# A change to a kernel

A Trainium2 kernel in raw Bass. Each change is traced through the code before it is run; then its result is given, and at the end why.

## The inputs

From the reference program:

~~~python
kernel_name = 'mk_decoder_preln_d1_seqx_r4_f2b62f'
~~~

The reference program's inputs, by name, type and shape:

~~~text
x: float32 [16, 128, 512]
ctx_2048: float32 [16, 128, 512]
mask_BxS2_ik0: int32 [16, 128]
L0_attn_time_maa_x: float32 [1, 1, 512]
L0_attn_time_maa_w: float32 [1, 1, 512]
L0_attn_time_maa_k: float32 [1, 1, 512]
L0_attn_time_maa_v: float32 [1, 1, 512]
L0_attn_time_maa_r: float32 [1, 1, 512]
L0_attn_time_maa_g: float32 [1, 1, 512]
L0_attn_time_maa_w1: float32 [512, 160]
L0_attn_time_maa_w2: float32 [5, 32, 512]
L0_attn_time_decay: float32 [1, 1, 512]
L0_attn_time_decay_w1: float32 [512, 64]
L0_attn_time_decay_w2: float32 [64, 512]
L0_attn_time_faaaa: float32 [8, 64]
L0_attn_W_r: float32 [512, 512]
L0_attn_W_k: float32 [512, 512]
L0_attn_W_v: float32 [512, 512]
L0_attn_W_g: float32 [512, 512]
L0_attn_W_o: float32 [512, 512]
L0_attn_ln_gamma: float32 [512]
L0_attn_ln_beta: float32 [512]
L0_xattn_Wq: float32 [512, 512]
L0_xattn_bq: float32 [512]
L0_xattn_Wk: float32 [512, 512]
L0_xattn_bk: float32 [512]
L0_xattn_Wv: float32 [512, 512]
L0_xattn_bv: float32 [512]
L0_xattn_Wo: float32 [512, 512]
L0_xattn_bo: float32 [512]
L0_xattn_ln_gamma: float32 [512]
L0_xattn_ln_beta: float32 [512]
L0_xattn_residual_scale: float32 []
L0_ffn_w1: float32 [2048, 512]
L0_ffn_b1: float32 [2048]
L0_ffn_w2: float32 [512, 2048]
L0_ffn_b2: float32 [512]
~~~

## The kernel

This version passes the check below. Parts that the changes do not touch are left out, as marked.

~~~python
from contextlib import ExitStack
import numpy as np
import concourse.bass as bass
from concourse import mybir
F32 = mybir.dt.float32
F32R = mybir.dt.float32r
BF16 = mybir.dt.bfloat16
I32 = mybir.dt.int32
I16 = mybir.dt.int16
ALU = mybir.AluOpType
ACT = mybir.ActivationFunctionType
AX_X = mybir.AxisListType.X
B, T, C = 16, 128, 512
P = 128
NC = C // P
PAIRS = B // 2
H, N = 8, 64
D_MIX, D_DECAY = 32, 64
MIX_ROWS = 3 * D_MIX + 2
# ... lines 20 to 23 left out
HALF = T // 2
# ... lines 25 to 49 left out
def rwkv_parts(nc, a, x_out, persist, space, psum, ctx, late, semaphores):
# ... lines 51 to 58 left out
    A = sb("A", [P, 2, 2, 2, NC, HALF])
# ... lines 60 to 63 left out
    S = sb("S", [P, NC, 2 * T])
# ... lines 65 to 67 left out
    masks = sb("masks", [P, len(LEVELS) + 1, HALF // 2], I32)
# ... lines 69 to 73 left out
    sm = sb("sm", [P, 3, 2 * H])
# ... lines 75 to 90 left out
    w1 = sb("w1", [P, NC, 5 * D_MIX])
    wd1 = sb("wd1", [P, NC, D_DECAY])
    wch = sb("wch", [P, FF // 4])
    xf = [sb(f"xf{s}", [P, NC, 2 * T]) for s in range(2)]
# ... lines 95 to 101 left out
    X0, X1 = psum["X0"], psum["X1"]
# ... lines 103 to 123 left out
    a1_done = sem("a1_done")
# ... lines 125 to 145 left out
    g_ready, k_ready, v_ready, r_ready = (sem(f"{n}_ready") for n in "gkvr")
# ... lines 147 to 181 left out
    within, across = A[:, 0, :, :, :, :], A[0:HALF, 1, :, :, :, :]
    K_flat = K[:, :, :].rearrange("p s n -> p (s n)")
    ysq = squares[:, :, :].rearrange("p g t -> p (g t)").rearrange("p (b c) -> p b c", b=2)
    dg = L[:, 2 * C - HALF // 2:2 * C - HALF // 2 + 2 * H]
# ... lines 186 to 206 left out
    def half_rows(side):
        return slice(HALF * side, HALF * side + HALF)
    def right_tokens(par, g, side, i):
        return R[head_rows(par), g, half_rows(side)].rearrange("p (n two m) -> p n two m", two=2, m=LEVELS[i])[:, :, 1, :]
    def level_ps(i):
        return (L, X2)[i % 2][:, :].rearrange("p (a b k t) -> p a b k t", a=2, b=2, k=NC)[:, :, :, :, 0:HALF // 2]
# ... lines 213 to 225 left out
    def sync(sp, x, ffn, done):
# ... lines 227 to 230 left out
        sp.dma_start(w1[:, :, :], a["w1"].rearrange("(k p) f -> p k f", p=P)).then_inc(cload, 16)
# ... lines 232 to 242 left out
        def load_part(p, part):
            if p > 0 or part > 0:
                sp.wait_ge(wch_used, 4 * p + part)
            sp.dma_start(wch[:, :], a["wff"][p, :, FF // 4 * part:FF // 4 * (part + 1)]).then_inc(wch_in, 16)
# ... lines 247 to 271 left out
            if p is not None:
                if p == 0:
                    sp.wait_ge(w2_lo, 3)
                    sp.dma_start(chunks(stage["g"]), weights_v["g"]).then_inc(wload["g"], 16)
                load_part(p, 0)
                if p == 0:
                    sp.wait_ge(wsplit_lo, 1)
                    sp.dma_start(chunks(stage["v"]), weights_v["v"]).then_inc(wload["v"], 16)
                load_part(p, 1)
            if q == 0:
                sp.wait_ge(wsplit_lo, 3)
                sp.dma_start(chunks(stage["o"]), weights_v["o"]).then_inc(wload["o"], 16)
            if p is not None:
                load_part(p, 2)
            if r is not None:
                sp.wait_ge(zl_ready, r + 1)
                sp.dma_start(y[:, :, :], x_v[r]).then_inc(xr_in, 16)
            if p is not None:
                load_part(p, 3)
        run(step)
        sp.wait_ge(x1_ready, PAIRS)
        sp.dma_start(o_v[PAIRS - 1], y[:, :, :]).then_inc(x1_out, 16)
        x["early"](2)
        sp.wait_ge(x1_out, 16 * PAIRS)
        sp.wait_ge(o_done, PAIRS)
        x["run"](ffn, done)
    def gpsimd(pool, x, ffn):
        def step(n, p, q, r):
            if r is not None:
                pool.wait_ge(y_var, r + 1)
                pool.tensor_tensor(sm[:, 2, :], sm[:, 1, :], mhalf[:, 0:2 * H], ALU.pow).then_inc(y_rstd, 1)
            if n is not None:
                pool.wait_ge(var_eps, n + 1)
                pool.tensor_tensor(rsf[:, :], vef[:, :], mhalf[:, 0:2], ALU.pow).then_inc(rstd, 1)
            if n == 0:
                pool.wait_ge(w2_in, 3 * 16)
                for w in "kr":
                    pool.dma_start(chunks(stage[w]), weights_v[w]).then_inc(wload[w], 16)
            if q == 0:
                pool.wait_ge(wsplit_lo, 5)
                pool.memset(A_flat, 0.0).then_inc(zeroed, 1)
            if last_projections(p, q):
                x["rstd"](0)
            if last_levels(q, r):
                x["rstd"](1)
        pool.wait_ge(mhalf_in, 16)
        run(step)
        x["run"](ffn)
    def scalar(act, x, ffn):
        def split_weight(n):
            act.wait_ge(wload[n], 16)
            act.activation(W[n][0][:, :, :], chunks(stage[n]), ACT.Copy).then_inc(wsplit_hi, 1)
        def high_v(part):
            act.wait_ge(v_centred, part + 1)
            act.activation(W["v"][0][:, 2 * part:2 * part + 2, :], chunks_2((X2, L)[part]), ACT.Copy).then_inc((v_hi, wsplit_hi)[part], 1)
        def abs_sum(p, part):
            act.wait_ge(wch_in, 64 * p + 16 * (part + 1))
            at = 4 * p + part
            act.activation(wch[:, :], wch[:, :], ACT.Abs, accum_out=persist["abs_sum"][:, at:at + 1]).then_inc(wch_used, 1)
        def stack_rows(j, at):
            act.activation(stack[at:at + D_MIX, j, :], a4[D_MIX * j:D_MIX * j + D_MIX, :], ACT.Copy).then_inc(stacked, 1)
        def stack_first(p):
            act.wait_ge(a_done, p + 1)
            if p > 0:
                act.wait_ge(m_done, 5 * p)
                act.wait_ge(g_stacked, 3 * p)
            act.activation(a4[:, :], X1[:, 0:2 * T], ACT.Tanh).then_inc(a_tanh, 1)
            act.wait_ge(a_tanh, 5 * p + 1)
            stack_rows(0, 0)
# ... lines 341 to 346 stand in the diff
                               X0[D_MIX * quarter:D_MIX * quarter + D_MIX, C:C + HALF], ACT.Tanh).then_inc(a_tanh, 1)
        def stack_second(p):
            for j in range(1, 4):
                stack_rows(j, 2 * D_MIX)
        def stack_last(p):
            act.wait_ge(a_tanh, 5 * (p + 1))
            for at in (0, 2 * D_MIX):
                act.activation(stack[at:at + D_MIX, 4, :], a5[0:D_MIX, :], ACT.Copy).then_inc(g_stacked, 1)
        def hi(p, j):
            n = "wkvgr"[j]
            act.wait_ge(xf_ready, 5 * p + j + 1)
            if p > 0:
                act.wait_ge({"k": k_done, "v": v_done, "g": g_done, "r": r_done}[n], p)
            if n == "r":
                if p > 1:
                    act.wait_ge(o_done, p - 1)
            act.activation(half[n][0][:, :, :], xf[(j + 1) % 2][:, :, :], ACT.Copy).then_inc(hi_ready, 1)
        def accept_wide(r, i):
            act.wait_ge(level_half, 2 * (STEPS * r + i + 1))
            if i == STEPS - 1:
                for b in range(2):
                    act.activation(across[:, :, b, :, :], last_level_ps()[half_rows(b), :, :, :], ACT.Copy).then_inc(A_wide, 1)
                return
            act.wait_ge(diag_ready, r + 1)
            m = LEVELS[i]
            for side in range(2):
                rows = slice(HALF * side, HALF * side + m)
                out = within[rows, :, :, :, m:HALF].rearrange("p a b k m -> p (a b k) m")
                got = level_ps(i)[rows, :, :, :, :].rearrange("p a b k m -> p (a b k) m")
                act.activation(out, got, ACT.Copy).then_inc(A_wide, 1)
        def step(n, p, q, r):
            first = p == 0
            f, s_, t_ = p is not None, q is not None, r is not None
            if t_:
                act.wait_ge(bonus_turned, r + 1)
                act.activation(turned_bonus[:, :], X0[:, C:C + 2 * T], ACT.Copy).then_inc(bonus_out, 1)
            if s_:
                hi(q, 4)
            if last_levels(q, r):
                x["high_ctx"](0)
                x["high_x"](0)
                act.wait_ge(v_done, PAIRS)
                x["split_weight"]("v")
                act.wait_ge(g_done, PAIRS)
                x["split_weight"]("o")
            if f:
                act.wait_ge(xn_turned, p + 1)
                if p > 0:
                    act.wait_ge(xf_ready, 5 * p)
                else:
                    act.wait_ge(zeroed, 1)
                act.activation(xn_now(), X1[:, :].rearrange("p (g t) -> p g t", t=T), ACT.Copy).then_inc(xnT_ready, 1)
                if first:
                    act.wait_ge(w2_in, 3 * 16)
                    for raw, j0, j1 in w2_pieces:
                        act.activation(w2s[:, j0:j1, :].rearrange("d j c -> d (j c)"), raw[0:MIX_ROWS, 0:C * (j1 - j0)], ACT.Copy).then_inc(w2_hi, 1)
                elif q > 0:
                    abs_sum(p, 0)
            if q == 0:
                high_v(0)
            if s_:
                act.wait_ge(k_done, q + 1)
                if q == 0:
                    act.wait_ge(wsplit_lo, 2)
                elif q > 1:
                    act.wait_ge(level_half, 2 * STEPS * (q - 1))
                    act.wait_ge(K_up, 12 * (q - 1))
                act.activation(K[:, q % 2, :], X0[:, :], ACT.Copy).then_inc(k_ready, 1)
            if q == 0:
                high_v(1)
# ... lines 417 to 422 stand in the diff
                    x["bias_q"](0)
                accept_wide(r, 6)
            if f:
                stack_second(p)
                stack_last(p)
                if first:
                    split_weight("k")
                    abs_sum(p, 0)
            if s_:
                act.wait_ge(r_done, q + 1)
                if q > 0:
                    act.wait_ge(level_half, 2 * STEPS * q)
                act.activation(R[:, :, :].rearrange("p g t -> p (g t)"), X1[:, :], ACT.Copy).then_inc(r_ready, 1)
            if f:
                act.wait_ge(wd1_done, p + 1)
                if p > 1:
                    act.wait_ge(wd2_done, p - 1)
                act.activation(aw[p % 2][:, :], L[:, 0:T], ACT.Tanh).then_inc(aw_ready, 1)
                if not first:
                    abs_sum(p, 1)
            if last_projections(p, q):
                act.wait_ge(k_done, PAIRS)
                x["split_weight"]("q")
            if t_:
                act.wait_ge(y_done, r + 1)
                act.activation(ysq, X2[:, :].rearrange("p (b c) -> p b c", b=2), ACT.Square).then_inc(y_squared, 1)
                if r > 0:
                    act.wait_ge(x1_out, 16 * r)
                act.activation(y[:, :, :].rearrange("p b c -> p (b c)"), X2[:, :], ACT.Copy).then_inc(y_ready, 1)
            if f:
                hi(p, 1)
                if first:
                    abs_sum(p, 1)
            if q == 0:
                split_weight("g")
            if last_projections(p, q):
                x["split_weight"]("k")
            if last_levels(q, r):
                x["bias_k"](0)
                x["normalize"](1)
            if s_:
                act.wait_ge(wd2_done, q + 1)
                if q == 0:
                    act.wait_ge(cload_late, 9 * 16)
                else:
                    act.wait_ge(R_up, 12 * q)
                    act.wait_ge(K_up, 12 * q)
                    act.wait_ge(D_up, 5 * q)
                for k in range(NC):
                    act.activation(D[:, 2 * T * k:2 * T * (k + 1)].rearrange("p (b t) -> p b t", b=2),
                                   L[:, :].rearrange("p (b k t) -> p k b t", b=2, k=NC)[:, k, :, :], ACT.Exp,
                                   bias=tdec[:, k:k + 1]).then_inc(ew_ready, 1)
                act.wait_ge(ew_ready, NC * (q + 1))
                act.activation(D[:, 0:2 * NC * T], D[:, 0:2 * NC * T], ACT.Exp, scale=-1.0).then_inc(decay_ready, 1)
            if q == 0:
                split_weight("o")
            if s_:
                act.wait_ge(v_done, q + 1)
                if q > 0:
                    act.wait_ge(y_done, q)
                act.activation(V[:, :, :].rearrange("p b c -> p (b c)"), X0[:, :], ACT.Copy).then_inc(v_ready, 1)
            if t_:
                act.wait_ge(y_turned, r + 1)
                if r == 0:
                    act.wait_ge(setup, 5)
                else:
                    act.wait_ge(zl_ready, r)
                for k in range(NC):
                    act.activation(z[:, k, :], X2[:, 2 * T * k:2 * T * (k + 1)], ACT.Identity,
                                   bias=beta[:, k:k + 1], scale=gamma[:, k:k + 1]).then_inc(z_affine, 1)
            if last_projections(p, q):
                x["normalize"](0)
            if t_:
                act.wait_ge(z_gated, r + 1)
                act.wait_ge(r_done, min(r + 2, PAIRS))
                if r > 0:
                    act.wait_ge(o_done, r)
                act.activation(half["r"][0][:, :, :], z, ACT.Copy).then_inc(zh_ready, 1)
            if f:
                hi(p, 2)
            if s_:
                act.wait_ge(g_done, q + 1)
                if q > 0:
                    act.wait_ge(z_gated, q)
                act.activation(S[:, :, :].rearrange("p k t -> p (k t)"), X0[:, :], ACT.Tanh, scale=0.5).then_inc(g_tanh, 1)
            if f:
                hi(p, 3)
                abs_sum(p, 2)
            if n is not None:
                act.wait_ge(shifted, n + 1)
                for b in range(2):
                    act.activation(xt[:, b, :], xt[:, b, :], ACT.Identity, bias=shf[:, b:b + 1], scale=rsf[:, b:b + 1]).then_inc(xn_ready, 1)
            if f:
                abs_sum(p, 3)
            if first:
                split_weight("r")
            if last_levels(q, r):
                x["high_x"](1)
                x["copy_v"](0)
                x["high_ctx"](1)
                x["bias_high"]()
        run(step)
        x["run"](ffn)
    def tensor(pe, x, ffn):
        def turn(out, in_):
            return pe.transpose(out, in_, ident[:, :])
        def keep_busy(ps, count):
            for _ in range(count):
                pe.matmul(ps[:, 0:T], ident[:, :], ident[:, :], start=True, stop=True)
        def mix(p, j, ps):
            if j == 0:
                if p == 0:
                    pe.wait_ge(w2_lo, 3)
                    pe.wait_ge(ones_ready, 1)
                pe.wait_ge(a_tanh, 5 * (p + 1))
                pe.wait_ge(stacked, 8 * p + 2)
                pe.wait_ge(a_lo, 4 * p + 1)
            elif j == 1:
                pe.wait_ge(stacked, 8 * p + 6)
                pe.wait_ge(a_lo, 4 * p + 2)
            elif j == 2:
                pe.wait_ge(stacked, 8 * (p + 1))
                pe.wait_ge(a_lo, 4 * (p + 1))
            elif j == 3:
                pe.wait_ge(g_stacked, 3 * (p + 1))
            at = (0, 1, 2, 4, 3)[j]
# ... lines 549 to 554 stand in the diff
                mm = product(pe, ps[:, 2 * T * m:2 * T * (m + 1)],
                             (W[n][0][:, k, P * m:P * m + P], W[n][1][:, k, P * m:P * m + P]),
                             (xh[:, k, :], xl[:, k, :]), k == 0, k == NC - 1)
            return mm
        def token_major(n, xs, ps, b):
            xh, xl = xs
            for k in range(NC):
                mm = product(pe, ps[:, C * b:C * b + C],
                             (xh[:, k, T * b:T * b + T], xl[:, k, T * b:T * b + T]),
                             (W[n][0][:, k, :], W[n][1][:, k, :]), k == 0, k == NC - 1)
            return mm
        def centre_v(part):
            ps = (X2, L)[part]
            for k in range(NC // 2):
                for c in range(NC):
                    at = P * (2 * part + k)
                    mm = pe.matmul(ps[:, C * k + P * c:C * k + P * c + P], chunks(stage["v"])[:, c, at:at + P], centring[:, :], start=True, stop=True)
            mm.then_inc(v_centred, 1)
        def within_rows(b, side, h, first, last):
            rows = half_rows(side)
            return pe.matmul(X2[rows, C * b + N * h:C * b + N * h + N], within[rows, h % 2, b, h // 2, :],
                             V[rows, b, N * h:N * h + N], start=first, stop=last, skip_group_check=True)
        def across_rows(b, h, first, last):
            return pe.matmul(X2[half_rows(1), C * b + N * h:C * b + N * h + N], across[:, h % 2, b, h // 2, :],
                             V[half_rows(0), b, N * h:N * h + N], start=first, stop=last, skip_group_check=True)
        def values(part):
            for h in range(H):
                if part == 0:
# ... lines 583 to 593 stand in the diff
                pe.wait_ge(k_ready, r + 1)
                pe.wait_ge(r_ready, r + 1)
            if i == 0:
                pe.wait_ge(ew_ready, NC * (r + 1))
                if r > 0:
                    pe.wait_ge(A_wide, 4 * r)
            elif i == 1:
                if r > 0:
                    pe.wait_ge(x1_ready, r)
            else:
                pe.wait_ge(A_part, 5 * r + i - 1)
            ps = level_ps(i)
            for part in range(2):
                if i > 0:
                    pe.wait_ge(R_up, 12 * r + 2 * i - 1 + part)
                    pe.wait_ge(K_up, 12 * r + 2 * i - 1 + part)
                for k in range(NC // 2 * part, NC // 2 * (part + 1)):
                    for b in range(2):
                        g = 2 * k + b
                        if i == STEPS - 1:
                            for par in range(2):
                                mm = pe.matmul(last_level_ps()[half_rows(b), par, k, :], K[head_rows(par), r % 2, T * g:T * g + HALF],
                                               R[head_rows(par), g, half_rows(1)], start=True, stop=True)
                            continue
                        for side in range(2):
                            for par in range(2):
                                at = T * g + HALF * side
                                mm = pe.matmul(ps[half_rows(side), par, b, k, :], K[head_rows(par), r % 2, at:at + HALF],
                                               right_tokens(par, g, side, i), start=True, stop=True)
                mm.then_inc(level_half, 1)
        def step(n, p, q, r):
            f, s_, t_ = p is not None, q is not None, r is not None
            if t_:
                if r == 0:
                    pe.wait_ge(setup, 5)
                if r == 0:
                    keep_busy(X2, 10)
                pe.wait_ge(rk_ready, r + 1)
                pe.wait_ge(g_ready, r + 1)
                for k in range(NC):
                    mm = pe.matmul(X0[XD * k:XD * k + XD, C:C + 2 * T], usel[:, k, :], PY[:, k, :], start=True, stop=True)
                mm.then_inc(bonus_turned, 1)
            def first_k():
                if q == 0:
                    pe.wait_ge(wsplit_lo, 1)
                else:
                    pe.wait_ge(g_ready, q)
                pe.wait_ge(lo_ready, 4 * q + 1)
                pe.wait_ge(mix_ready, 5 * q + 3)
                channel_major("k", X0, 0)
            if q == 0:
                first_k()
                channel_major("k", X0, 1)
                channel_major("k", X0, 2)
                channel_major("k", X0, 3).then_inc(k_done, 1)
            if f:
                if p == 0:
                    keep_busy(X2, 8)
                pe.wait_ge(xn_ready, 2 * (p + 1))
                if p > 0:
                    pe.wait_ge(mix_ready, 5 * p)
                for k in range(NC):
                    for b in range(2):
                        mm = turn(X1[:, (2 * k + b) * T:(2 * k + b + 1) * T], xt[:, b, P * k:P * k + P])
                mm.then_inc(xn_turned, 1)
            if q == 0:
                pe.wait_ge(wload["v"], 16)
                pe.wait_ge(cload_late, 9 * 16)
                centre_v(0)
                pe.wait_ge(aw_ready, 1)
                centre_v(1)
            if s_ and q > 0:
                first_k()
            last = last_levels(q, r)
            if t_:
                level(r, 0)
            if s_ and q > 0:
                channel_major("k", X0, 1)
            if t_:
                level(r, 1)
            if last:
                x["turn_x"](0)
            if t_:
                pe.wait_ge(bonus_out, r + 1)
            if s_ and q > 0:
                channel_major("k", X0, 2)
            if t_:
                pe.wait_ge(A_part, 5 * r + 1)
                for b in range(2):
                    mm = pe.matmul(dg.rearrange("p (a b k) -> p b a k", a=2, b=2)[:, b, :, :], turned_bonus[:, T * b:T * b + T],
                                   ident[:, :].rearrange("p (k m) -> p m k", m=XD)[:, 0:2, :], start=True, stop=True)
                mm.then_inc(bonus_done, 1)
                level(r, 2)
            if last:
                pe.wait_ge(g_ready, PAIRS)
                x["q_chunk"](0, 0)
            if s_ and q > 0:
                channel_major("k", X0, 3).then_inc(k_done, 1)
            if t_:
                level(r, 3)
            if last:
                x["q_chunk"](0, 1)
            if s_ and q > 0:
                if f:
                    pe.wait_ge(xnT_ready, p + 1)
                pe.wait_ge(lo_ready, 4 * (q + 1))
                channel_major("r", X1, 2)
            if t_:
                level(r, 4)
            if last:
                x["q_chunk"](0, 2)
            if s_ and q > 0:
                channel_major("r", X1, 3)
            if f:
                pe.wait_ge(xnT_ready, p + 1)
                if p == 0:
                    keep_busy(X2, 14)
                    pe.wait_ge(cload, 2 * 16)
                if q == 0:
                    keep_busy(X1, 14)
                pe.wait_ge(xxx_ready, NC * (p + 1))
# ... lines 715 to 727 stand in the diff
                channel_major("r", X1, 2)
# ... lines 729 to 734 stand in the diff
                level(r, 6)
            if last:
                x["k_chunk"](0, 0)
            if s_:
                if f:
                    pe.wait_ge(a_tanh, 5 * p + 1)
                channel_major("r", X1, 0)
            if f:
                if p == 0:
                    keep_busy(X2, 18)
                    pe.wait_ge(cload_late, 9 * 16)
                mix(p, 0, X0)
                if s_:
                    channel_major("r", X1, 1).then_inc(r_done, 1)
                pe.wait_ge(mix_ready, 5 * p + 1)
                mix(p, 1, X0)
            if t_:
                pe.wait_ge(diag_ready, r + 1)
                pe.wait_ge(A_wide, 4 * (r + 1))
                pe.wait_ge(v_ready, r + 1)
                values(0).then_inc(y_begun, 1)
            if s_ and not f:
                channel_major("r", X1, 1).then_inc(r_done, 1)
            if last:
                x["k_chunk"](0, 1)
            if f:
                pe.wait_ge(xf_ready, 5 * p + 1)
                for k in range(NC):
                    for b in range(2):
                        mm = pe.matmul(L[D_DECAY * b:D_DECAY * b + D_DECAY, 0:T], wd1[:, k, :],
                                       xf[1][:, k, T * b:T * b + T], start=k == 0, stop=k == NC - 1)
                mm.then_inc(wd1_done, 1)
            if t_:
                pe.wait_ge(y_begun, r + 1)
                values(1).then_inc(y_done, 1)
            if last:
                x["k_chunk"](0, 2)
                x["k_chunk"](0, 3)
                x["sum_weights"]()
                x["project_bv"]()
                x["v_rows"](0, 0)
            if f:
                pe.wait_ge(mix_ready, 5 * p + 2)
                mix(p, 2, X0)
            if s_:
                pe.wait_ge(aw_ready, p + 1 if f else q + 1)
                for k in range(NC):
                    for b in range(2):
                        rows = slice(D_DECAY * b, D_DECAY * b + D_DECAY)
                        mm = pe.matmul(L[:, C * b + T * k:C * b + T * k + T], wd2[rows, P * k:P * k + P], aw[q % 2][rows, :], start=True, stop=True)
                mm.then_inc(wd2_done, 1)
                if q == 0:
                    pe.wait_ge(wsplit_lo, 3)
                    keep_busy(X2, 14)
                pe.wait_ge(lo_ready, 4 * q + 2)
                if f:
                    pe.wait_ge(mix_ready, 5 * p + 3)
                else:
                    pe.wait_ge(k_ready, q + 1)
                token_major("v", half["v"], X0, 0)
            if s_:
                token_major("v", half["v"], X0, 1).then_inc(v_done, 1)
            if f:
                if s_:
                    pe.wait_ge(r_ready, q + 1)
                    pe.wait_ge(rk_ready, q + 1)
                mix(p, 3, X1)
            if t_:
# ... lines 803 to 810 left out
            if s_:
# ... lines 812 to 815 left out
                for m in range(NC):
                    mm = channel_major("g", X0, m)
# ... lines 818 to 823 left out
            if t_:
# ... lines 825 to 834 left out
    def vector(dve, x, ffn):
# ... lines 836 to 853 left out
        def shift(p):
            dve.wait_ge(xnT_ready, p + 1)
            dve.tensor_tensor(eights(xx), xnT[:, :, :, 0:T].rearrange("p k b t -> p (k b) t"), xn_now(), ALU.subtract).then_inc(xx_ready, 1)
        def maa_x(p):
# ... lines 858 to 862 left out
            for k in range(NC):
                dve.scalar_tensor_tensor(
                    xf[0][:, k, :].rearrange("p (b t) -> p b t", b=2), xx[:, k, :].rearrange("p (b t) -> p b t", b=2),
                    maa[:, k:k + 1], xnT[:, k, :, 1:T + 1], ALU.mult, ALU.add).then_inc(xxx_ready, 1)
        def mix(p, j):
# ... lines 868 to 871 left out
            elif j == 1:
                dve.wait_ge(a1_done, p + 1)
# ... lines 874 to 878 left out
            ps = (X0, X0, X0, X1, X1)[j]
            dve.tensor_tensor(xf[(j + 1) % 2][:, :, :].rearrange("p k t -> p (k t)"), ps[:, :],
                              xx[:, :, :].rearrange("p k t -> p (k t)"), ALU.mult).then_inc(mix_ready, 1)
        def xf_sum(p, j):
            dve.wait_ge(mix_ready, 5 * p + j + 1)
            out = xf[(j + 1) % 2]
            dve.tensor_tensor(eights(out), eights(out), xn_now(), ALU.add).then_inc(xf_ready, 1)
        def lo(p, j):
            dve.wait_ge(hi_ready, 4 * p + j)
            xh, xl = half["wkvgr"[j]]
            dve.tensor_tensor(xl[:, :, :], xf[(j + 1) % 2][:, :, :], xh[:, :, :].bitcast(F32), ALU.subtract).then_inc(lo_ready, 1)
        def accept(i):
            m = LEVELS[i]
            if i == 0:
                out = within.rearrange("p a b k (n two) -> p (a b k) n two", two=2)[:, :, :, 1]
                got = level_ps(i).rearrange("p a b k n -> p (a b k) n")
                dve.tensor_tensor(out, got, wide(masks[:, 0, :].bitcast(F32).unsqueeze(1), [P, 4 * NC, HALF // 2]), ALU.mult).then_inc(A_part, 1)
# ... lines 896 to 898 left out
            mask = wide(masks[:, i, :].rearrange("p (n m) -> p n m", m=m).unsqueeze(1), [P, 4 * NC, HALF // 2 // m, m])
            dve.copy_predicated(out, mask, got).then_inc(A_part, 1)
        def level(r, i):
            m = LEVELS[i]
            for part in range(2):
                dve.wait_ge(level_half, 2 * (STEPS * r + i) + part + 1)
                if i == 0:
                    dve.wait_ge(decay_ready, r + 1)
                    dve.wait_ge(rk_ready, r + 1)
                else:
                    dve.wait_ge(R_up, 12 * r + 2 * i)
                    dve.wait_ge(D_up, 5 * r + i)
                    dve.wait_ge(K_up, 12 * r + 2 * i)
                groups = slice(NC * part, NC * (part + 1))
                right = R[:, groups, :].rearrange("p g (n two m) -> p (g n) two m", two=2, m=m)[:, :, 1, :]
                count = NC * T // (2 * m)
                decay = level_D(i, 0)[:, count * part:count * (part + 1)]
                dve.tensor_tensor(right, right, wide(decay.unsqueeze(2), right.shape), ALU.mult).then_inc(R_up, 1)
                left = K[:, r % 2, NC * T * part:NC * T * (part + 1)].rearrange("p (n two m) -> p n two m", two=2, m=m)[:, :, 0, :]
                late = level_D(i, 1)[:, count * part:count * (part + 1)]
                dve.tensor_tensor(left, left, wide(late.unsqueeze(2), left.shape), ALU.mult).then_inc(K_up, 1)
            if i < 5:
                dve.tensor_tensor(D_all(i + 1), level_D(i, 0), level_D(i, 1), ALU.mult).then_inc(D_up, 1)
                if i > 0:
                    dve.wait_ge(A_part, 5 * r + i)
                elif r > 0:
                    dve.wait_ge(y_done, r)
                if i > 0:
                    absorb(i)
                accept(i)
        heads = [P, 2 * H, N]
        def by_head(t):
            return t[:, :, :].rearrange("p b (h n) -> p (b h) n", n=N)
        def place_bonus(r):
            dve.wait_ge(bonus_done, r + 1)
            dve.wait_ge(A_part, 5 * (r + 1))
            absorb(5)
            shape = [P, 4 * NC, HALF]
            dve.copy_predicated(within.rearrange("p a b k t -> p (a b k) t"), wide(diagonal.unsqueeze(1), shape),
                                wide(dg.unsqueeze(2), shape)).then_inc(diag_ready, 1)
        def rk(q):
            dve.wait_ge(r_ready, q + 1)
            dve.wait_ge(k_ready, q + 1)
            dve.tensor_tensor(PY[:, :, :].rearrange("p k t -> p (k t)"), X1[:, :], K[:, q % 2, :], ALU.mult).then_inc(rk_ready, 1)
        def lower_stack(p):
            for j in range(4):
                dve.wait_ge(stacked, 8 * p + (1, 3, 4, 5)[j])
                dve.tensor_tensor(stack[D_MIX:2 * D_MIX, j, :], a4[D_MIX * j:D_MIX * j + D_MIX, :], stack[0:D_MIX, j, :].bitcast(F32),
                                  ALU.subtract).then_inc(a_lo, 1)
        def lower_g(p):
            dve.wait_ge(g_stacked, 3 * p + 2)
            dve.tensor_tensor(stack[D_MIX:2 * D_MIX, 4, :], a5[0:D_MIX, :], stack[0:D_MIX, 4, :].bitcast(F32),
                              ALU.subtract).then_inc(g_stacked, 1)
        def y_stats(r):
            dve.wait_ge(y_squared, r + 1)
            dve.tensor_reduce(sm[:, 0, :], ysq.rearrange("p b (h n) -> p (b h) n", n=N), AX_X, ALU.add).then_inc(y_sums, 1)
            dve.wait_ge(y_sums, r + 1)
            dve.tensor_scalar(sm[:, 1, :], sm[:, 0, :], 1.0 / N, EPS_WKV, ALU.mult, ALU.add).then_inc(y_var, 1)
        def y_scale(r):
            dve.wait_ge(y_rstd, r + 1)
            dve.wait_ge(y_ready, r + 1)
            dve.tensor_tensor(by_head(y), by_head(y), wide(sm[:, 2, :].unsqueeze(2), heads), ALU.mult).then_inc(y_scaled, 1)
        def z_gate(r):
            dve.wait_ge(z_affine, NC * (r + 1))
            dve.wait_ge(g_ready, r + 1)
            dve.tensor_tensor(z, z, S[:, :, :], ALU.mult).then_inc(z_gated, 1)
        def low_v(part):
            dve.wait_ge((v_hi, wsplit_hi)[part], (1, 3)[part])
            rows = slice(2 * part, 2 * part + 2)
            low = dve.tensor_tensor(W["v"][1][:, rows, :], chunks_2((X2, L)[part]), W["v"][0][:, rows, :].bitcast(F32), ALU.subtract)
            if part == 1:
                low.then_inc(wsplit_lo, 1)
        def prepare():
            dve.wait_ge(cload_late, 9 * 16)
            dve.wait_ge(setup, 1)
            for par in range(2):
                dve.tensor_copy(usel[N * par:N * par + N, :, par], bonus[N * par:N * par + N, :]).then_inc(setup, 1)
            dve.tensor_scalar(gamma[:, :], gamma[:, :], 0.5, None, ALU.mult).then_inc(setup, 1)
            dve.tensor_scalar(beta[:, :], beta[:, :], 0.5, None, ALU.mult).then_inc(setup, 1)
        def step(n, p, q, r):
# ... lines 979 to 992 stand in the diff
                x["clear"]()
            if last:
# ... lines 995 to 1000 stand in the diff
                level(r, 2)
                level(r, 3)
            if f:
                maa_x(p)
                if first:
                    low = slice(2 * D_MIX, 3 * D_MIX + 1)
                    for i, (raw, j0, j1) in enumerate(w2_pieces):
                        dve.wait_ge(w2_hi, i + 1)
                        rows = w2s[low, j0:j1, :].rearrange("d j c -> d (j c)")
                        dve.tensor_tensor(rows, raw[low, 0:C * (j1 - j0)], rows.bitcast(F32), ALU.subtract).then_inc(w2_lo, 1)
                    dve.tensor_scalar(stack[3 * D_MIX:MIX_ROWS, :, :].rearrange("d j t -> d (j t)"),
                                      wide(ident[3 * D_MIX:MIX_ROWS, 0:1], [2, 5 * 2 * T]), 0.0, 1.0, ALU.mult, ALU.add).then_inc(ones_ready, 1)
            if q == 0:
                low_v(0)
                low_v(1)
# ... lines 1016 to 1023 stand in the diff
                mix(p, 0)
                xf_sum(p, 0)
            if first:
                split_weight("k")
            if closing:
                x["norm"](0)
            if last:
                x["split_weight"]("v")
                x["norm"](1)
            if f:
                mix(p, 1)
            if f:
                lower_g(p)
                xf_sum(p, 1)
            if s_:
                rk(q)
            if f:
                mix(p, 2)
            if t_:
                y_stats(r)
            if last:
                x["split_weight"]("o")
            if f:
                lo(p, 1)
            if closing:
                x["norm_shift"](0)
            if last:
                x["norm_shift"](1)
            if f:
                xf_sum(p, 2)
            if t_:
                y_scale(r)
            if closing:
                x["split_weight"]("q")
            if last:
                x["bounds"]()
                x["sum_bias"]()
            if q == 0:
                split_weight("g")
            if q == 0:
                split_weight("o")
            if f:
                mix(p, 3)
                xf_sum(p, 3)
            if t_:
                z_gate(r)
                dve.wait_ge(zh_ready, r + 1)
                dve.tensor_tensor(half["r"][1][:, :, :], z, half["r"][0][:, :, :].bitcast(F32), ALU.subtract).then_inc(zl_ready, 1)
            if last:
                x["low_x"](1)
                x["low_ctx"](1)
            if n is not None:
                norm(n)
            if f:
                lo(p, 2)
            if s_:
                dve.wait_ge(g_tanh, q + 1)
                flat = S[:, :, :].rearrange("p k t -> p (k t)")
                dve.scalar_tensor_tensor(flat, flat, 1.0, X0[:, :], ALU.add, ALU.mult).then_inc(g_ready, 1)
            if n is not None:
                norm_shift(n)
            if closing:
                x["split_weight"]("k")
                x["prepare"]()
            if f:
                lo(p, 3)
                mix(p, 4)
                xf_sum(p, 4)
            if first:
                split_weight("r")
            if t_:
# ... lines 1095 to 1105 left out
def cross_parts(nc, a, x_out, persist, space, psum, ctx, semaphores):
    over = space.over
    small = Space(nc, space.spots["w1"] + 4 * NC * 2 * T)
# ... lines 1109 to 1126 left out
    Q = over("Q", [P, NC, 2 * T], F32, "w1")
# ... lines 1128 to 1160 left out
    PFa, PFb, S = psum["X0"], psum["X1"], psum["S"]
# ... lines 1162 to 1174 left out
    q_ready, k_ready = sem("q_ready"), sem("k_ready")
# ... lines 1176 to 1323 left out
    def scalar(act):
# ... lines 1325 to 1349 left out
        def bias_k(p):
            add_bias(p, PFb, bk, K, k_done, k_ready)
# ... lines 1352 to 1423 left out
    def tensor(pe):
# ... lines 1425 to 1467 left out
        def scores(q, b):
            if b == 0:
                pe.wait_ge(q_ready, NC * (q + 1))
                pe.wait_ge(k_ready, NC * (q + 1))
# ... lines 1472 to 1494 left out
        def turn_x(p):
            pe.wait_ge(xn_ready, 2 * (p + 1))
            if reached(p, 1):
                pe.wait_ge(k_ready, NC * p)
# ... lines 1499 to 1563 left out
        def finish(f):
# ... lines 1565 to 1568 left out
            pe.wait_ge(k_ready, NC * PAIRS)
# ... lines 1570 to 1744 left out
def ffn_parts(nc, a, x_out, persist, space, psum, ctx):
# ... lines 1746 to 1777 left out
    S = psum["S"]
# ... lines 1779 to 1937 left out
    def tensor(pe):
# ... lines 1939 to 1976 left out
        def out(b, part):
            if part == 0:
# ... lines 1979 to 1983 left out
            for k in range(NF // 2 * part, NF // 2 * (part + 1)):
                mm = pe.matmul(O[:, :], hqT[b % 2][:, k, :], w2q[:, k, :], start=k == 0, stop=k == NF - 1)
            if part == 1:
# ... lines 1987 to 2002 left out
    def vector(dve):
# ... lines 2004 to 2047 left out
        def middle_scale(m):
# ... lines 2049 to 2060 left out
            if m == B - 1:
                for part in range(2):
                    columns = slice(FF // 2 * part, FF // 2 * (part + 1))
# ... lines 2064 to 2101 left out
def decoder_layer(nc, a, out):
# ... lines 2103 to 2105 left out
    with ExitStack() as ctx:
        projections = ctx.enter_context(nc.psum_tensor("P4", [P, 4, C], F32))
        psum = {"F": projections, "S": ctx.enter_context(nc.psum_tensor("S4", [P, 4, C], F32))}
        for n, at in (("X0", 0), ("X1", 2)):
# ... lines 2110 to 2131 left out
def kernel(**inputs):
# ... lines 2133 to 2139 left out
    masks = np.zeros((P, len(LEVELS) + 1, HALF // 2), np.int32)
    masks[:, len(LEVELS) - 1:] = np.tile(np.eye(HALF, dtype=np.int32), (2, 1)).reshape(P, 2, HALF // 2)
    for i, m in enumerate(LEVELS[:-1]):
        for j in range(HALF // 2):
            for start in (j // m * 2 * m, HALF + j // m * 2 * m):
                masks[start:start + m, i, j] = 1
    masks[:, 0] = masks[:, 0].astype(np.float32).view(np.int32)
    w1, w2 = np.asarray(inputs["L0_ffn_w1"]), np.asarray(inputs["L0_ffn_w2"])
    arrays = {
# ... lines 2149 to 2152 left out
        "w1": attn("time_maa_w1"),
        "w2": np.concatenate([attn("time_maa_w2").reshape(5, D_MIX, C).transpose(1, 0, 2)] * 3
# ... lines 2155 to 2161 left out
        "wff": np.concatenate([w1.T.reshape(NC, P, FF),
# ... lines 2163 to 2186 left out
~~~

## The check

Each version is built for the chip and then run in the instruction-level simulator with its race detector on. The run must end, and the outputs must be finite and agree with the reference within bounds. A version can fail by a data race, a semaphore race, a deadlock, NaN or inf, wrong values, a read of memory that it has not written, or a refusal by the build. The simulator fills memory that was never written with NaN and refuses most reads of bytes that still belong to an earlier tile.

## Change 1, to the kernel above

~~~diff
--- before.py
+++ after.py
@@ -341,6 +341,7 @@
             stack_rows(0, 2 * D_MIX)
             for j in range(1, 4):
                 stack_rows(j, 0)
+        def narrow_tanh(p):
             act.wait_ge(a1_done, p + 1)
             for quarter in range(4):
                 act.activation(a5[0:D_MIX, HALF * quarter:HALF * quarter + HALF],
@@ -417,6 +418,7 @@
                 abs_sum(p, 0)
             if f:
                 stack_first(p)
+                narrow_tanh(p)
             if t_:
                 accept_wide(r, 5)
                 if last_levels(q, r):
@@ -549,6 +551,14 @@
             for k in range(NC):
                 mm = pe.matmul(ps[:, 2 * T * k:2 * T * (k + 1)], w2s[:, at, P * k:P * k + P], stack[:, at, :], start=True, stop=True)
             mm.then_inc(m_done, 1)
+        def narrow(p, q):
+            if q is not None:
+                pe.wait_ge(k_ready, q + 1)
+            for k in range(NC):
+                for quarter in range(4):
+                    mm = pe.matmul(X0[D_MIX * quarter:D_MIX * quarter + D_MIX, C:C + HALF], w1[:, k, 4 * D_MIX:5 * D_MIX],
+                                   xf[0][:, k, HALF * quarter:HALF * quarter + HALF], start=k == 0, stop=k == NC - 1)
+            mm.then_inc(a1_done, 1)
         def channel_major(n, ps, m):
             xh, xl = half[n]
             for k in range(NC):
@@ -583,11 +593,9 @@
                     across_rows(0, h, h == 0, False)
                     within_rows(1, 1, h, h == 0, False)
                 else:
+                    across_rows(1, h, False, h == H - 1)
                     within_rows(0, 1, h, False, h == H - 1)
                 mm = within_rows(part, 0, h, h == 0, h == H - 1)
-            if part == 1:
-                for h in range(H):
-                    mm = across_rows(1, h, False, h == H - 1)
             return mm
         def level(r, i):
             if i == 0:
@@ -715,13 +723,8 @@
                 for k in range(NC):
                     mm = pe.matmul(X1[:, 0:2 * T], w1[:, k, 0:4 * D_MIX], xf[0][:, k, :], start=k == 0, stop=k == NC - 1)
                 mm.then_inc(a_done, 1)
-                if s_:
-                    pe.wait_ge(k_ready, q + 1)
-                for k in range(NC):
-                    for quarter in range(4):
-                        mm = pe.matmul(X0[D_MIX * quarter:D_MIX * quarter + D_MIX, C:C + HALF], w1[:, k, 4 * D_MIX:5 * D_MIX],
-                                       xf[0][:, k, HALF * quarter:HALF * quarter + HALF], start=k == 0, stop=k == NC - 1)
-                mm.then_inc(a1_done, 1)
+                if not t_:
+                    narrow(p, q)
             if q == 0:
                 pe.wait_ge(lo_ready, 4)
                 pe.wait_ge(wsplit_lo, 2)
@@ -729,6 +732,8 @@
                 channel_major("r", X1, 3)
             if t_:
                 level(r, 5)
+            if t_ and f:
+                narrow(p, q)
             if last:
                 x["q_chunk"](0, 3)
             if t_:
@@ -979,14 +984,14 @@
             first = p == 0
             f, s_, t_ = p is not None, q is not None, r is not None
             closing, last = last_projections(p, q), last_levels(q, r)
-            if s_:
+            if s_ and not t_:
                 lo(q, 4)
-            if f:
-                shift(p)
             if t_:
                 if r == 0:
                     dve.wait_ge(zeroed, 2)
                 level(r, 0)
+            if f:
+                shift(p)
             if closing:
                 dve.wait_ge(m_done, 5 * PAIRS)
                 dve.wait_ge(wch_used, 4 * PAIRS)
@@ -995,6 +1000,8 @@
                 x["low_ctx"](0)
             if t_:
                 level(r, 1)
+            if s_ and t_:
+                lo(q, 4)
             if last:
                 x["low_x"](0)
             if t_:
@@ -1016,8 +1023,8 @@
                 prepare()
             if t_:
                 level(r, 4)
+                level(r, 5)
                 place_bonus(r)
-                level(r, 5)
             if f:
                 lower_stack(p)
             if f:
~~~

### Trace

1. The hunks, in order.
   - ACT: `stack_first` is cut in two, and the tail becomes `narrow_tanh(p)` (waits `a1_done`, reads X0 bank 1, writes `a5`, increments `a_tanh`).
   - ACT: `narrow_tanh(p)` is called directly after `stack_first(p)`.
   - PE: a new `narrow(p, q)` holds the `w1` quarter matmuls into `X0[.., C:C + HALF]`.
   - PE: in `values`, `across_rows(1, h, ...)` moves inside the head loop of part 1.
   - PE: `narrow` stays in place when r is None, otherwise it follows `level(r, 5)`.
   - DVE: with t_, `lo(q, 4)` moves behind `level(r, 1)`, and `shift(p)` moves behind `level(r, 0)`.
   - DVE: `level(r, 5)` now comes before `place_bonus(r)`.

2. ACT split. The instruction sequence is the same: tanh, five stack copies, wait `a1_done >= p + 1`, four quarter tanhs. `a_tanh` still rises by 5 per p and `stacked` by 5 before the wait. This changes nothing on ACT.

3. `narrow` on PE. For p = 0 and p = 1 (r None) it runs at the old place. For p = 2, q = 1, r = 0 it follows `level(0, 5)`; for p = 7, q = 6, r = 5 likewise. Each p gets exactly one `a1_done`. X0 bank 1 held the k projection, and `pe.wait_ge(k_ready, q + 1)` orders the ACT copy of X0 before the write. The operand `xf[0]` comes from `maa_x(p)`, already covered by the earlier PE wait `xxx_ready >= NC * (p + 1)`. The next writer of `xf[0]` is DVE `mix(p, 1)`, which has `dve.wait_ge(a1_done, p + 1)`. The next PE writer of X0 is `mix(p, 0, X0)`, which waits `a_tanh >= 5 * (p + 1)`. Those waits cover the move.

4. Can the later `a1_done` close a cycle? PE `level(r, 5)` needs `A_part >= 5r + 4` and `R_up`, `K_up` at 12r + 9 and 12r + 10, all from DVE `level(r, 3)` and `level(r, 4)`. DVE `level(r, 4)` needs PE level 4, issued before `a_done`. None of these needs ACT's `narrow_tanh`. ACT waits there, then goes to `accept_wide(r, 5)`. PE `level(r, 6)` needs DVE level 5, which needs PE level 5 only. No cycle.

5. `values`. Part 0 writes bank 0 rows 64-127 from row tile 0 (`across_rows(0)`), bank 1 rows 64-127 from row tile 64 (`within_rows(1, 1)`), and bank 0 rows 0-63 from row tile 0. Part 1 now issues per h: across(1), row tile 0, bank 1, rows 64-127; within(0, 1), row tile 64, bank 0, rows 64-127; within(1, 0), row tile 0, bank 1, rows 0-63. Does the start at h = 0 of within(1, 0) clear bits the across sums need? The Trainium skill's PSUM page says a first matmul clears the bank only on the quadrants it writes, here 0 and 1, while across adds in quadrants 2 and 3. Row tiles: in part 1, bank 0 sees tile 64 only and bank 1 sees tile 0 only, and `pe.wait_ge(y_begun, r + 1)` separates the parts. The last matmul is within(1, 0, h = 7); the skill's tensor-engine page says matmuls complete in program order, so `y_done` covers all. This closes.

6. `lo(q, 4)`. It waits `hi_ready >= 4q + 4`. ACT's `hi(q, 4)` sits early in the step and needs `xf_ready`, `r_done` and `o_done` from before. PE first needs `lo_ready >= 4 * (q + 1)` after `level(r, 3)`. PE levels 0 to 2 do not need it, so there is no cycle. It reads `xf[1]`, next written, while p is not None, by `mix(p, 0)` later on DVE. In the closing step `x["clear"]()` now runs before it. Clear's target is left out; its waits name `m_done` and `wch_used`, not xf, so nothing printed shows an overlap.

7. `shift(p)` after `level(r, 0)`. Level 0 needs PE level 0, which follows xn_turned and `first_k`; their inputs (`xn_ready`, `mix_ready >= 5p`, `lo_ready >= 4q + 1`, `g_ready >= q`) are from the previous DVE step. Only `maa_x`, later, uses `xx`. No cycle.

8. `level(r, 5)` before `place_bonus(r)`. DVE level 5 needs `level_half` of PE level 5, `R_up` at 12r + 10 and `D_up` at 5r + 5; all exist without place_bonus. ACT `accept_wide(r, 5)` waits `diag_ready`, so its writes to `within` still follow place_bonus. No deadlock.

9. What did the old order protect? `place_bonus` reads `dg = L[:, 2 * C - HALF // 2:...]`, columns 992 to 1007, which lie in bank 1 of L. PE `level(r, 6)` writes `last_level_ps()` after waiting `A_part >= 5r + 5`, `R_up` and `K_up` at 12r + 11 and 12r + 12. The last two counts come from DVE level 5. Before, level 5 stood behind place_bonus on DVE, so the PE write followed the read. Now the counts are raised first, and PE has no `diag_ready` wait until `values(0)`. PE level 6 and the DVE read of dg are unordered.

10. Do they share a bank? `last_level_ps` is left out. It cannot be X2: ACT `accept_wide(r, 5)` reads both banks of X2, and PE level 6 has no `A_wide` wait. X1 holds stack and r sums, and X0 bank 1 holds narrow's sums; L, which even levels use, remains. Within L, level 6 loops `for par in range(2)` with operands at `head_rows(par)`, two row tiles writing the same partitions `half_rows(b)`. The skill's PSUM page says different row tiles must not write one bank × quadrant at the same time. In `level_ps` the `a` axis (par) is outermost, 512 columns each, so each par has its own bank. The same need for level 6 puts par = 1 in bank 1 of L, where dg is, on all four quadrants. Only a bank-0 placement of all 512 columns would escape, and it would put both row tiles in one bank.

11. Consequence. From r = 0, PE matmuls into L bank 1 may run while DVE reads `dg` from that bank. Even without shared bytes, the PSUM page counts a TensorE write with a VectorE read of one bank × quadrant as a collision. Other PE writes of L (wd1, wd2) follow `values(0)` and its `diag_ready` wait, so they are safe.

12. Weighing. Steps 2 to 7 close on printed waits, except the unseen target of clear. The one lost order is step 9: level 6 against place_bonus, with the bank inferred from the row-tile rule. The forecast is an unordered PSUM bank access, first met at r = 0; a pass would need `last_level_ps` wholly in L bank 0.

Verdict before the run: it fails with a data race (chance of passing: 35 in 100).

### Result

The version failed with a data race.

~~~text
PsumBankConflict: PSUM bank conflict (core 0): PE WRITE(S4) and the earlier DVE READ(S4) both use PSUM bank 7, partitions 0-31, and nothing orders them: the earlier instruction is DVE instruction #132 and engine PE is only synchronized with DVE instructions through #128.
Prior Instruction I-9832 : DVE CopyPredicated out=[dt.float32@A_56_set:[[2048, 128], [1, 1024]]] in=[dt.int32@masks_75_set+192:[[256, 128], [0, 16], [1, 64]], dt.float32@S4_set+2016:[[2048, 128], [1, 16], [0, 64]]]  update:S[r_diag_ready]++1
Current Instruction I-3118 :  PE Matmult out=[dt.float32@S4_set+1536:[[2048, 64], [1, 64]]] in=[dt.float32@R_54_set+65600:[[1024, 64], [1, 64]], dt.float32@K_57_set+131072:[[2048, 64], [1, 64]]] start_tensor_calc=True stop_tensor_calc=True tile_size=(64, 64) tile_position=(64, 0) 
~~~

## Trying a fix

Step 9 found this fault: DVE instruction #132 is `place_bonus` reading `dg` at S4+2016, while PE `level(r, 6)`, writing S4+1536 in the same bank 7, is synchronized only through #128. PE lacks a `diag_ready` wait before that level.

~~~diff
--- before.py
+++ after.py
@@ -738,4 +738,5 @@
                 x["q_chunk"](0, 3)
             if t_:
+                pe.wait_ge(diag_ready, r + 1)
                 level(r, 6)
             if last:
~~~

`place_bonus(r)` raises `diag_ready` once per r, so the wait puts its read of `dg` before every matmul of level 6. It needs only `bonus_done`, `A_part` and DVE `level(r, 5)`, all fed by earlier PE work, so no cycle forms. DVE keeps the changed order. The remaining risk is a hidden fault elsewhere, such as `x["clear"]()` now preceding `lo(q, 4)`, whose target is left out; a pass remains likelier. Chance of passing: 83 in 100.

The patched version passed the check.

The patched version passes, so the wait closes the bank conflict and no further fault shows in the simulator; it was not run on a chip. The patch cures the fault and keeps every line of the change. It gives up the overlap of `level(r, 6)` on PE with `place_bonus(r)` on DVE. Putting `place_bonus(r)` back before DVE `level(r, 5)` would be another place to mend. The forecast's doubt about `x["clear"]()` guessed at left-out lines.

## Why change 1 failed

The deciding rule is in the message and in the Trainium skill's PSUM page: a TensorE write and a VectorE read of one bank and quadrant at once raise a collision, even at disjoint columns. Before the change, the `R_up` and `K_up` counts of DVE `level(r, 5)` followed `place_bonus(r)` on one queue and so covered its read. A chip could return wrong data whenever the two overlap; not run.

The trace in hindsight. Steps 9 and 11 decided it, and both hold.

Step 9's "columns 992 to 1007, which lie in bank 1 of L" holds: 2016 less 992 is 1024, so L starts at column 1024 of S4. Step 10 had to infer the bank, since `last_level_ps` is left out; its exclusion of X2 rests on printed code and holds. The printed output, row tile 64 at column 1536 of S4, bears out par = 1 in bank 1 of L.

Step 6 rested on the left-out target of `clear`; the failing run does not settle that, but the patched version keeps the moved `lo(q, 4)` and passes.

Step 7 is false in "Only `maa_x`, later, uses `xx`": DVE `mix(p, j)` reads `xx` too, and `xn_ready` is raised by ACT, not by DVE. Both `maa_x` and `mix` follow `shift(p)` on the DVE queue, and `xn_ready` comes from ACT's previous step, so its conclusion stands.

To carry over. When a block moves ahead of another on one engine, list every wait elsewhere that the moved block's increments satisfy. Then check which reads and writes of the block it passed those waits were also covering: PSUM by bank and quadrant, SBUF by bytes. Each of them that conflicts with work behind the wait needs another order.
